# A change to a kernel

A Trainium2 kernel in raw Bass. Each change is traced through the code before it is run; then its result is given, and at the end why.

## The inputs

From the reference program:

~~~python
kernel_name = 'mk_hybrid_d2_jaxref_r8_b94b4c'
~~~

The reference program's inputs, by name, type and shape:

~~~text
L0_attn_a_x: float32 [16, 512, 128]
L0_attn_a_w_qkv: float32 [128, 384]
L0_attn_a_b_qkv: float32 [384]
L0_attn_a_w_out: float32 [128, 128]
L0_attn_a_b_out: float32 [128]
L0_attn_b_wq: float32 [1024, 128]
L0_attn_b_wk: float32 [256, 128]
L0_attn_b_wv: float32 [256, 128]
L0_attn_b_wo: float32 [128, 1024]
L0_attn_b_q_norm_w: float32 [64]
L0_attn_b_k_norm_w: float32 [64]
L0_ffn_W1: float32 [8, 128, 512]
L0_ffn_b1: float32 [8, 512]
L0_ffn_W2: float32 [8, 512, 128]
L0_ffn_b2: float32 [8, 128]
L0_ffn_Wr: float32 [128, 8]
L0_ffn_br: float32 [8]
L1_attn_a_wq: float32 [128, 128]
L1_attn_a_wk: float32 [128, 128]
L1_attn_a_wv: float32 [128, 128]
L1_attn_a_wo: float32 [128, 128]
L1_attn_b_Wq: float32 [128, 128]
L1_attn_b_Wk: float32 [128, 128]
L1_attn_b_Wv: float32 [128, 128]
L1_attn_b_Wb: float32 [128, 4]
L1_attn_b_conv_q: float32 [128, 4]
L1_attn_b_conv_k: float32 [128, 4]
L1_attn_b_conv_v: float32 [128, 4]
L1_attn_b_fir_long: float32 [4, 32, 64]
L1_attn_b_fir_short: float32 [4, 32, 5]
L1_attn_b_W1: float32 [144, 128]
L1_attn_b_b1: float32 [128]
L1_attn_b_W2: float32 [128, 4]
L1_attn_b_b2: float32 [4]
L1_attn_b_log_temp: float32 [4]
L1_attn_b_base_bias: float32 [4, 4]
L1_attn_b_conv_residual_logit: float32 [4]
L1_attn_b_rms_w: float32 [32]
L1_attn_b_Wo: float32 [128, 128]
L1_ffn_W_r: float32 [128, 128]
L1_ffn_W_k: float32 [128, 128]
L1_ffn_W_v: float32 [128, 128]
L1_ffn_mu_r: float32 [128]
L1_ffn_mu_k: float32 [128]
~~~

## The kernel

This version passes the check below. Parts that the changes do not touch are left out, as marked.

~~~python
import concourse.bass as bass
from concourse import mybir
from contextlib import ExitStack
F32 = mybir.dt.float32
BF16 = mybir.dt.bfloat16
ACT = mybir.ActivationFunctionType
ALU = mybir.AluOpType
AX = mybir.AxisListType
P = 128
B, T, C = 16, 512, 128
TPS = T // P
NT = B * TPS
LN_EPS = 1e-5
MASKED = -1e30
class Stage:
# ... lines 16 to 28 left out
    def sb(self, name, shape, dt=F32):
        return self.stack.enter_context(self.nc.sbuf_tensor(f"{self.tag}_{name}", shape, dt))
    def ps(self, name, shape, dt=F32):
        return self.stack.enter_context(self.nc.psum_tensor(f"{self.tag}_{name}", shape, dt))
    def sem(self, name):
        self.sems.append(self.nc.alloc_semaphore(f"{self.tag}_{name}"))
        return self.sems[-1]
# ... lines 36 to 104 left out
H, D = 16, 8
STRIP = 32
PAIRS = H // 2
UNITS = TPS * PAIRS
# ... lines 109 to 113 left out
def attention16(nc, tag, io, X, stats, identity, causal, rope, biased):
    with Stage(nc, tag) as s:
# ... lines 116 to 143 left out
        exp_bank = s.ps("exp_bank", [P, 2, 2, T])
        out_bank = s.ps("out_bank", [P, H // 4, P])
        misc = s.ps("misc", [P, T])
# ... lines 147 to 149 left out
        misc_full, misc_free = s.sem("misc_full"), s.sem("misc_free")
# ... lines 151 to 159 left out
        rec_ready, waited = s.sem("rec_ready"), s.sem("waited")
# ... lines 161 to 166 left out
        uses = early + [(8 * t + 6, ("MAX", t + 1)) for t in range(4)]
        uses += [(8 * t + 10 + k, (what, t)) for t in range(3) for k, what in enumerate(("HEADS", "OT", "Y"))]
        uses = sorted(uses, key=lambda e: e[0]) + [(UNITS, ("HEADS", 3)), (UNITS, ("OT", 3)), (UNITS, ("Y", 3))]
        NM = len(uses)
        first = [e for e in uses if e[1] in [x[1] for x in early] or e[1] == ("MAX", 4)]
        NF = len(first)
        def at(b, n, c):
            return (b + 1) * n + c
        def steps(b, prologue):
            if prologue:
                return [(u, what, NM - NF + j) for j, (u, what) in enumerate(first)]
            return [(u, what, j) for j, (u, what) in enumerate(uses)]
# ... lines 179 to 194 left out
        def _(sp):
# ... lines 196 to 207 left out
            def body(sp, b, par, prologue, half):
                index = {what: j for _, what, j in steps(b, prologue)}
                def rows(t):
# ... lines 211 to 246 left out
        def _(pool):
# ... lines 248 to 264 left out
            def body(pool, b, par, prologue, half):
                index = {what: j for _, what, j in steps(b, prologue)}
# ... lines 267 to 291 left out
        def _(pe):
# ... lines 293 to 312 left out
            def body(pe, b, par, prologue, half):
# ... lines 314 to 317 left out
                def misc_use(what, j):
                    if not (prologue and what == "HT"):
                        pe.wait_ge(misc_free, at(b, NM, j))
                    if what == "HT":
                        pe.wait_ge(hn_ready, b + 2)
                        for t in range(TPS):
                            last = nc.tensor.transpose(misc[:, t * P:(t + 1) * P], hn[:, t, :], identity[:, :])
                    elif what in ("Q", "K", "QS", "KS"):
                        name = {"Q": "q", "K": "k", "QS": "q_swapped", "KS": "k_swapped"}[what]
                        last = nc.tensor.matmul(misc[:, :], w[name][:, :], hT[:, :], start=True, stop=True)
                    elif what == "V":
                        for t in range(TPS):
                            o = misc[:, t * P:(t + 1) * P]
                            last = nc.tensor.matmul(o, hT[:, t * P:(t + 1) * P], w["v"][:, :],
                                                    start=True, stop=not biased)
                            if biased:
                                last = nc.tensor.matmul(o, ones_row[:, :], bias_row[:, 0, :], start=False, stop=True)
                    elif what[0] == "MAX":
                        tt = what[1] % 4
                        pe.wait_ge(max_done, at(b, 2 * UNITS, 2 * u))
                        last = nc.tensor.transpose(misc[0:H, 0:P], M[:, tt % 2, :], identity[:, :])
                    elif what[0] == "HEADS":
                        pe.wait_ge(heads_kept, at(b, TPS, what[1] + 1))
                        for k in range(H // 4):
                            last = nc.tensor.transpose(misc[:, k * P:(k + 1) * P], heads_out[:, k * P:(k + 1) * P],
                                                       identity[:, :])
                    elif what[0] == "OT":
                        last = nc.tensor.transpose(misc[:, 0:P], on[:, :], identity[:, :])
                    else:
                        last = nc.tensor.matmul(misc[:, 0:C], oT[:, :], w["out"][:, :], start=True, stop=not biased)
                        if biased:
                            last = nc.tensor.matmul(misc[:, 0:C], ones_row[:, :], bias_row[:, 1, :],
                                                    start=False, stop=True)
                    last.then_inc(misc_full, 1)
# ... lines 352 to 393 left out
        def _(act):
# ... lines 395 to 403 left out
            def body(act, b, par, prologue, half):
                to = (par + 1) % 2
                for u in units:
                    if not prologue and (u == UNITS or u % PAIRS == 1 and u > 1):
                        keep_heads(b, (u - 1) // PAIRS - (u != UNITS))
                    for _, what, j in [e for e in steps(b, prologue) if e[0] == u]:
                        if what in ("HT", "Q", "K", "QS", "KS", "V") or what[0] in ("MAX", "OT"):
                            act.wait_ge(misc_full, at(b, NM, j + 1))
                        if what == "HT":
                            nc.scalar.activation(hT[:, :], misc[:, :], ACT.Copy).then_inc(misc_free, 1)
                        elif what in ("Q", "K", "QS", "KS"):
# ... lines 415 to 418 left out
                            if biased:
                                nc.scalar.activation(dst, misc[:, :], ACT.Identity,
                                                     bias=bias_col[:, side:side + 1]).then_inc(misc_free, 1)
                            else:
                                nc.scalar.activation(dst, misc[:, :], ACT.Copy).then_inc(misc_free, 1)
                        elif what == "V":
                            if prologue:
                                act.wait_ge(prepared, PREPARED)
                            nc.scalar.activation(V[:, to, :, :, 0:D],
                                                 misc[:, :].rearrange("p (t h d) -> p t h d", t=TPS, d=D),
                                                 ACT.Copy).then_inc(misc_free, 1)
                        elif what[0] == "MAX":
# ... lines 431 to 434 left out
                            nc.scalar.activation(MT[:, tt % 2, :], misc[0:H, 0:P], ACT.Copy, scale=-1.0)\
                                .then_inc(misc_free, 1)
                        elif what[0] == "OT":
                            nc.scalar.activation(oT[:, :], misc[:, 0:P], ACT.Copy).then_inc(misc_free, 1)
# ... lines 439 to 446 left out
        def _(dve):
            nc.vector.memset(QS[:, :, :, :], 0.0).then_inc(prepared, 1)
            dve.sem_inc(max_done, 2 * (UNITS - LEAD))
            def normalise(b, t):
                heads = misc[:, :].rearrange("p (h d) -> p h d", d=STRIP)
                nc.vector.reciprocal(rec[:, :], heads[:, :, D]).then_inc(rec_ready, 1)
                dve.wait_ge(rec_ready, b * TPS + t + 1)
                nc.vector.tensor_tensor(on[:, :].rearrange("p (h d) -> p h d", d=D), heads[:, :, 0:D],
                                        rec[:, :].unsqueeze(2).to_broadcast([P, H, D]), ALU.mult)\
                    .then_inc(misc_free, 1)
            def body(dve, b, par, prologue, half):
                if not prologue:
                    dve.wait_ge(misc_full, at(b, NM, 0))
# ... lines 460 to 464 left out
                for u in units:
                    for _, what, j in [e for e in steps(b, prologue) if e[0] == u]:
                        if what[0] == "HEADS":
                            dve.wait_ge(misc_full, at(b, NM, j + 1))
                            normalise(b, what[1])
                        if what[0] == "Y":
                            tile = bass.ds(b * TPS + what[1], 1)
                            dve.wait_ge(misc_full, at(b, NM, j + 1))
                            x = X[:, tile, :].rearrange("p o c -> p (o c)")
                            nc.vector.tensor_tensor(x, x, misc[:, 0:C], ALU.add).then_inc(misc_free, 1)
# ... lines 475 to 482 left out
E, FF = 8, 512
# ... lines 484 to 487 left out
def tile_of(x, tile):
    return x[:, bass.ds(tile, 1), :].rearrange("p o c -> p (o c)")
def mixture(nc, tag, io, X, stats, identity, sorted_in, sorted_out):
    with Stage(nc, tag) as s:
# ... lines 492 to 497 left out
        top, total, gate = s.sb("top", [P, NT]), s.sb("total", [P, NT]), s.sb("gate", [P, NT])
        ex = s.sb("ex", [P, NT, E])
        chosen = s.sb("chosen", [P, NT, E], BF16)
        iota_e, iota_k = s.sb("iota_e", [P, E]), s.sb("iota_k", [P, SORTED + SPARE])
        before, ones16 = s.sb("before", [P, P], BF16), s.sb("ones16", [P, P], BF16)
# ... lines 503 to 508 left out
        place = s.sb("place", [P, NT])
# ... lines 510 to 513 left out
        index = s.sb("index", [P, 2, TPS], mybir.dt.int32)
        rows = s.sb("rows", [P, 4, C])
# ... lines 516 to 537 left out
        index_ready, added = s.sem("index_ready"), s.sem("added")
# ... lines 539 to 574 left out
        def _(pool):
# ... lines 576 to 581 left out
            g.memset(before[:, :], 1.0).then_inc(made, 1)
# ... lines 583 to 603 left out
            with pool.Fori(0, B // 2) as i:
                for n in range(2):
                    pool.wait_ge(index_ready, i * 2 + n + 1)
                    pool.sem_inc(waited, 1)
                    pool.wait_ge(added, i * 2 + n + 1)
# ... lines 609 to 615 left out
        def _(pe):
# ... lines 617 to 646 left out
            def turn(k, n4, n2):
                pe.wait_ge(rows_in[n4], 16 * (k[0] + k[1] + 1))
                nc.tensor.transpose(t_bank[:, n2, 0:P], rows[:, n4, :], identity[:, :]).then_inc(rows_turned, 1)
# ... lines 650 to 678 left out
        def _(act):
# ... lines 680 to 688 left out
            nc.scalar.activation(ex[:, :, :], L[:, :, :], ACT.Exp).then_inc(exp_ready, 1)
# ... lines 690 to 711 left out
        def _(dve):
# ... lines 713 to 715 left out
            dve.sem_inc(added, 2)
# ... lines 717 to 746 left out
            v.tensor_tensor(L[:, :, :], L[:, :, :], over_experts(top[:, :]), ALU.subtract).then_inc(shifted_ready, 1)
# ... lines 748 to 770 left out
            v.tensor_tensor(ex[:, :, :], t_bank[:, 0, :].rearrange("p (t e) -> p t e", e=E),
                            over_tiles(base[:, :]), ALU.add).then_inc(places_kept, 1)
# ... lines 773 to 782 left out
            def rows_and_places(b, n):
                v.tensor_copy(index[:, n, :], place_int[:, bass.ds(b * TPS, TPS)]).then_inc(step, 1)
# ... lines 785 to 792 left out
            def fetch(k, n4):
                e = dve.value_load(expert_int[0:1, bass.ds(k, 1)], min_val=0, max_val=E - 1)
                v.tensor_copy(own[:, n4, :], tile_of(experts, e))
                v.tensor_copy(own_b2[:, n4, :], tile_of(b2, e)).then_inc(own_ready, 1)
# ... lines 797 to 806 left out
            def place_of(b, n):
                v.tensor_copy(index[:, n, :], place_int[:, bass.ds(b * TPS, TPS)]).then_inc(index_ready, 1)
# ... lines 809 to 811 left out
            with dve.Fori(0, B // 2) as i:
                for n in range(2):
# ... lines 814 to 820 left out
                    last.then_inc(added, 1)
                    place_of(b + 2, n)
def channel_mix(nc, tag, io, X, stats, identity):
    with Stage(nc, tag) as s:
# ... lines 825 to 839 left out
        k_done, relu_done, squares_ready = s.sem("k_done"), s.sem("relu_done_2"), s.sem("squares_ready")
        r_done, gate_ready = s.sem("r_done_2"), s.sem("gate_ready_2")
        y_done, product_ready, added = s.sem("y_done_2"), s.sem("product_ready"), s.sem("added_2")
# ... lines 843 to 845 left out
        def _(sp):
            for n in "rkv":
                sp.dma_start(w[n][:, :], io[f"w_{n}"]).then_inc(loaded, 16)
# ... lines 849 to 862 left out
        def _(pe):
# ... lines 864 to 873 left out
            with pe.Fori(0, B // 2) as i:
                for n in range(2):
# ... lines 876 to 888 left out
                    pe.wait_ge(squares_ready, b + 1)
                    pe.wait_ge(added, b + 1)
# ... lines 891 to 895 left out
        def _(act):
# ... lines 897 to 901 left out
            with act.Fori(0, B // 2) as i:
                for n in range(2):
# ... lines 904 to 908 left out
                    nc.scalar.activation(squared[:, n, :], act_k[:, n, :], ACT.Square).then_inc(squares_ready, 1)
                    act.wait_ge(r_done, b + 3)
                    act.wait_ge(added, b + 1)
# ... lines 912 to 917 left out
        def _(dve):
            dve.sem_inc(mixed, 2)
            dve.sem_inc(added, 2)
# ... lines 921 to 928 left out
            with dve.Fori(0, B // 2) as i:
                for n in range(2):
# ... lines 931 to 945 left out
                    nc.vector.tensor_tensor(x, x, product[:, n, :], ALU.add).then_inc(added, 1)
QH, KVH, HD, WINDOW = 16, 4, 64, 64
REP = QH // KVH
NORMED = QH + KVH
RMS_EPS = 1e-6
G_UNITS = TPS * KVH
G_LEAD = KVH + 1
BAND = P + WINDOW
def window_attention(nc, tag, io, X, stats, identity):
    with Stage(nc, tag) as s:
        wq, wkv, wo = s.sb("wq", [P, QH * HD]), s.sb("wkv", [P, 2 * KVH * HD]), s.sb("wo", [P, 8, C])
        norm_w = s.sb("norm_w", [P, 2])
        ident16 = s.sb("ident16", [P, P], BF16)
        mask_qk = s.sb("mask_qk", [P, BAND], BF16)
        mask_kq = s.sb("mask_kq", [P, P], BF16)
        mask_prev = s.sb("mask_prev", [P, WINDOW], BF16)
        select = s.sb("select", [QH, QH, P], BF16)
        hn, hT = s.sb("hn", [P, TPS, C]), s.sb("hT", [P, T])
        raw = s.sb("raw", [P, NORMED, HD])
# ... lines 965 to 971 stand in the diff
        M, MT = s.sb("M", [P, 2, QH]), s.sb("MT", [QH, 2, P], BF16)
        probs, probs_prev = s.sb("probs", [P, 2, REP, P]), s.sb("probs_prev", [P, 2, REP, WINDOW])
# ... lines 974 to 981 stand in the diff
        squares_ready, ssq_ready, rms_step = s.sem("squares_ready"), s.sem("ssq_ready"), s.sem("rms_step")
        rms_ready, scaled_ready = s.sem("rms_ready"), s.sem("scaled_ready")
# ... lines 984 to 1001 stand in the diff
        def at(b, n, c):
# ... lines 1003 to 1009 stand in the diff
            body(eng, -1, 1, True)
            with eng.Fori(0, B // 2) as i:
                body(eng, i * 2, 0, False)
                body(eng, i * 2 + 1, 1, False)
        LOADED, MADE = 16 * 7, 8
        block = s.block()
        @block.sync
        def _(sp):
# ... lines 1018 to 1020 left out
            for j, n in enumerate(("q_norm", "k_norm")):
                for x in range(2):
                    sp.dma_start(norm_w[HD * x:HD * (x + 1), j:j + 1], io[n].unsqueeze(1)).then_inc(loaded, 16)
        @block.gpsimd
        def _(pool):
# ... lines 1026 to 1039 left out
            g.affine_select(out=mask_prev[:, :], in_=mask_prev[:, :], compare_op=ALU.is_gt, fill=MASKED,
                            base=-WINDOW, pattern=[[-1, WINDOW]], channel_multiplier=1).then_inc(made, 1)
            pool.wait_ge(made_step, 6)
            g.affine_select(out=mask_qk[:, :], in_=mask_qk[:, :], compare_op=ALU.is_ge, fill=MASKED, base=WINDOW,
                            pattern=[[-1, BAND]], channel_multiplier=1).then_inc(made, 1)
            g.affine_select(out=mask_kq[:, :], in_=mask_kq[:, :], compare_op=ALU.is_gt, fill=MASKED, base=WINDOW,
                            pattern=[[-1, P]], channel_multiplier=1).then_inc(made, 1)
            pool.wait_ge(loaded, LOADED)
            g.tensor_tensor(norm_w[:, 0:1], norm_w[:, 0:1], norm_w[:, 1:2], ALU.mult).then_inc(made, 1)
# ... lines 1049 to 1055 stand in the diff
                    pool.sem_inc(waited, 1)
                    g.tensor_scalar(rms[:, :], ssq[:, :], 1.0 / HD, RMS_EPS, ALU.mult, ALU.add).then_inc(rms_step, 1)
# ... lines 1058 to 1064 stand in the diff
                    g.tensor_copy(KT16[:, to, :, t * P:(t + 1) * P], KT[:, to, :, t * P:(t + 1) * P])\
                     .then_inc(cast_ready, 1)
            pairs_of(body, pool)
        @block.tensor
        def _(pe):
            pe.sem_inc(misc_full, NM - NF)
            pe.sem_inc(max_scores, 2 * (G_UNITS - G_LEAD))
            pe.sem_inc(scores, G_UNITS)
            pe.sem_inc(pv_done, G_UNITS)
            pe.wait_ge(loaded, LOADED)
            pe.wait_ge(made, MADE)
            def pv(b, par, u):
                t, g = u // KVH, u % KVH
                pe.wait_ge(exp_done, at(b, G_UNITS, u + 1))
                pe.wait_ge(norm_ready, at(b, G_UNITS, u))
                for a in range(REP):
                    o = out_bank[:, a * (HD + 1):(a + 1) * (HD + 1)]
                    last = nc.tensor.matmul(o, probs[:, u % 2, a, :], V[:, par, t, g, :], start=True, stop=True)
                    if t:
                        last = nc.tensor.matmul(o[0:WINDOW], probs_prev[P - WINDOW:, u % 2, a, :],
                                                V[P - WINDOW:, par, t - 1, g, :], start=False, stop=True,
                                                skip_group_check=True)
                last.then_inc(pv_done, 1)
# ... lines 1088 to 1096 stand in the diff
                            last = nc.tensor.transpose(misc[:, t * P:(t + 1) * P], hn[:, t, :], identity[:, :])
                    elif kind in ("QA", "QB", "KV"):
                        w = {"QA": wq[:, 0:T], "QB": wq[:, T:], "KV": wkv[:, :]}[kind]
                        last = nc.tensor.matmul(misc[:, :], hT[:, t * P:(t + 1) * P], w, start=True, stop=True)
                    elif kind in ("TQA", "TQB", "TK"):
                        if kind == "TQA":
                            pe.wait_ge(scaled_ready, at(b, TPS, t + 1))
# ... lines 1104 to 1110 stand in the diff
                        last = nc.tensor.transpose(misc[0:QH, 0:P], M[:, t % 2, :], identity[:, :])
                    elif kind in ("YT0", "YT1"):
                        pe.wait_ge(norm_ready, at(b, G_UNITS, KVH * (t + 1)))
                        for x in range(4):
                            q = x + (4 if kind == "YT1" else 0)
                            last = nc.tensor.transpose(misc[:, x * P:(x + 1) * P], on[:, q * P:(q + 1) * P],
                                                       identity[:, :])
                    else:
                        for q in range(8):
# ... lines 1120 to 1130 stand in the diff
                        t, g = (n % G_UNITS) // KVH, n % KVH
                        if g == 0:
                            pe.wait_ge(cast_ready, at(b, TPS, t + 1) if n >= G_UNITS else at(b, TPS, 0))
                        rows, i = slice(64 * (g % 2), 64 * (g % 2) + 64), g // 2
                        W, c0 = (BAND, t * P - WINDOW) if t else (P, 0)
                        for half in range(2):
                            if not (prologue and n == G_UNITS):
                                pe.wait_ge(max_done, at(b, 2 * G_UNITS, 2 * u + half - 1))
                            for x in range(2):
                                nc.tensor.matmul(max_bank[:, half, x * W:(x + 1) * W],
                                                 QT16[rows, pb, i, t, 2 * half + x, :],
                                                 KT16[rows, pb, i, c0:c0 + W], start=True, stop=True)
                            nc.tensor.matmul(max_bank[:, half, 0:2 * W].rearrange("p (x k) -> p x k", x=2),
                                             ident16[:, :],
# ... lines 1145 to 1156 stand in the diff
                                         QT[rows, par, i, t, :, :].rearrange("p a q -> p (a q)"),
                                         start=True, stop=True)
                        nc.tensor.matmul(o.rearrange("p (a q) -> p a q", a=REP), ident16[:, :],
                                         mask_kq[:, :].unsqueeze(1).to_broadcast([P, REP, P]),
                                         start=False, stop=True, skip_group_check=True)
                        for a in range(REP):
                            oa = exp_bank[:, u % 2, a * P:(a + 1) * P]
                            last = nc.tensor.matmul(oa, select[:, REP * g + a, :], MT[:, t % 2, :],
# ... lines 1165 to 1195 stand in the diff
                        elif kind in ("QA", "QB", "KV"):
                            if kind == "QA" and not (prologue and t == 0):
                                act.wait_ge(scaled_ready, at(b, TPS, t))
                            h0, nh = {"QA": (0, 8), "QB": (8, 8), "KV": (16, 4)}[kind]
                            flat = lambda x: x[:, h0:h0 + nh, :].rearrange("p h d -> p (h d)")
                            nc.scalar.activation(flat(raw), misc[:, 0:nh * HD], ACT.Copy)
                            last = nc.scalar.activation(flat(squares), misc[:, 0:nh * HD], ACT.Square)
                            if kind == "KV":
                                last.then_inc(squares_ready, 1)
                                last = nc.scalar.activation(V[:, to, t, :, 0:HD],
                                                            misc[:, KVH * HD:].rearrange("p (h d) -> p h d", d=HD),
                                                            ACT.Copy)
                        elif kind in ("TQA", "TQB"):
                            last = nc.scalar.activation(QT[:, to, 0 if kind == "TQA" else 1, t, :, :]
                                                        .rearrange("p a q -> p (a q)"), misc[:, :], ACT.Copy)
                        elif kind == "TK":
                            last = nc.scalar.activation(KT[:, to, :, t * P:(t + 1) * P],
                                                        misc[:, 0:2 * P].rearrange("p (i k) -> p i k", i=2),
                                                        ACT.Identity, scale=norm_w[:, 0:1])
                        elif kind == "MAX":
                            last = nc.scalar.activation(MT[:, t % 2, :], misc[0:QH, 0:P], ACT.Copy, scale=-1.0)
                        else:
                            q0 = 0 if kind == "YT0" else 4
# ... lines 1219 to 1224 stand in the diff
                        act.wait_ge(pv_done, at(b, G_UNITS, u - 1))
                        last = nc.scalar.activation(probs[:, u % 2, :, :].rearrange("p a q -> p (a q)"),
# ... lines 1227 to 1242 stand in the diff
                o = out_bank[:, 0:REP * (HD + 1)].rearrange("p (a d) -> p a d", a=REP)
# ... lines 1244 to 1251 stand in the diff
            def body(dve, b, par, prologue):
                if not prologue:
                    dve.wait_ge(misc_full, at(b, NM, 0))
                for t in range(TPS):
                    tile = (b + 1) * TPS + t
                    last = v.tensor_scalar(hn[:, t, :], tile_of(X, tile), stats[:, bass.ds(tile, 1), 0],
                                           stats[:, bass.ds(tile, 1), 1], ALU.subtract, ALU.mult)
                last.then_inc(hn_ready, 1)
# ... lines 1260 to 1270 stand in the diff
                        W = BAND if t else P
                        for half in range(2):
                            dve.wait_ge(max_scores, at(b, 2 * G_UNITS, 2 * u + half + 1))
                            h = REP * g + 2 * half
# ... lines 1275 to 1292 stand in the diff
DH, DK = 4, 32
TAPS = 4
QKV = 3 * C
L2_EPS = 1e-6
REACH = 2 * P
FILTER_PAD = 3 * P
CH_GROUP = 8
def delta_inputs(nc, tag, io, X, stats, identity, v_all, beta, qk_dram):
    with Stage(nc, tag) as s:
# ... lines 1302 to 1316 left out
        squares_ready, ssq_ready = s.sem("squares_ready"), s.sem("ssq_ready")
# ... lines 1318 to 1337 left out
        def _(pool):
# ... lines 1339 to 1343 left out
            with pool.Fori(0, B // 2) as i:
                for n in range(2):
                    b = i * 2 + n
                    pool.wait_ge(silu_done, b + 2)
                    g.tensor_tensor(squares[:, :, :], qk[:, n, :, :], qk[:, n, :, :], ALU.mult)\
                     .then_inc(squares_ready, 1)
                    pool.wait_ge(ssq_ready, b + 1)
                    pool.sem_inc(waited, 1)
                    g.tensor_scalar(scale[:, :], ssq[:, :], L2_EPS, None, ALU.add).then_inc(scale_step, 1)
# ... lines 1353 to 1403 left out
        def _(dve):
# ... lines 1405 to 1417 left out
            with dve.Fori(0, B // 2) as i:
                for n in range(2):
# ... lines 1420 to 1425 left out
                    dve.wait_ge(squares_ready, b + 1)
# ... lines 1427 to 1434 left out
def long_filters(nc, tag, io, v_all, filtered):
    groups = C // CH_GROUP
    HALF = B * (TPS + 1) // 2
    with Stage(nc, tag) as s:
# ... lines 1439 to 1449 left out
        def _(sp):
            def load(g, n):
                for j, name in enumerate(("short", "long")):
                    rows = io[name]
# ... lines 1454 to 1523 left out
def delta_rule(nc, tag, io, identity, v_all, beta, qk_dram, delta_dram):
    LEVELS = 7
    NL = LEVELS - 1
    with Stage(nc, tag) as s:
# ... lines 1528 to 1533 left out
        X, XT, AT = s.sb("X", [P, 2, DH, P]), s.sb("XT", [P, 2, DH, P]), s.sb("AT", [P, 2, DH, P])
        local = s.sb("local", [P, 2, DH, P])
        Y = s.sb("Y", [P, 2, DH, P])
        R, U = s.sb("R", [P, C]), s.sb("U", [P, C])
        S, dS = s.sb("S", [P, C]), s.sb("dS", [P, C])
# ... lines 1539 to 1545 left out
        scaled, turns_done, turned_kept = s.sem("scaled"), s.sem("turns_done"), s.sem("turned_kept_1")
# ... lines 1547 to 1582 left out
        def _(pool):
# ... lines 1584 to 1592 left out
            def body(i, b, n):
                for t in range(TPS):
# ... lines 1595 to 1603 left out
                    g.tensor_tensor(heads(vb[:, m, :]), heads(vt), w, ALU.mult).then_inc(scaled, 1)
# ... lines 1605 to 1613 left out
        def _(pe):
            pe.sem_inc(s_done, 1)
            pe.wait_ge(made, MADE)
            def body(i, b, n):
                def first(t):
                    m = t % 2
                    c = b * TPS + t
                    pe.wait_ge(scaled, c + 1)
# ... lines 1622 to 1629 left out
                    for h in range(DH):
                        rows = slice(DK * h, DK * h + DK)
# ... lines 1632 to 1712 left out
        def _(dve):
# ... lines 1714 to 1723 left out
            def body(i, b, n):
                dve.wait_ge(s_done, b * TPS + 1)
                v.memset(S[:, :], 0.0).then_inc(s_kept, 1)
                for t0 in (0, 2):
# ... lines 1728 to 1749 left out
                    for t in (t0, t0 + 1):
# ... lines 1751 to 1753 left out
                        if t < TPS - 1:
# ... lines 1755 to 1758 left out
                            v.tensor_tensor(S[:, :], S[:, :], dS[:, :], ALU.add).then_inc(s_kept, 1)
            pairs(body, dve)
SOURCES = 4
KINDS = 4
FLOOR = 0.05
SUM_EPS = 1e-5
def gated_sum(nc, tag, io, X, stats, identity, v_all, filtered, delta_dram):
    TH = TPS * DH
    with Stage(nc, tag) as s:
# ... lines 1768 to 1774 left out
        half = s.sb("half", [P, TH * SOURCES])
# ... lines 1776 to 1784 left out
        logits, top = s.sb("logits", [P, TH, SOURCES]), s.sb("top", [P, TH])
# ... lines 1786 to 1795 left out
        centred, squares_ready = s.sem("centred"), s.sem("squares_ready")
# ... lines 1797 to 1801 left out
        ms_ready, rms_step, rms_ready = s.sem("ms_ready"), s.sem("rms_step"), s.sem("rms_ready")
        waited = s.sem("waited")
        floor_done, on_step, on_ready, added = s.sem("floor_done"), s.sem("on_step"), s.sem("on_ready"), s.sem("added")
# ... lines 1805 to 1820 left out
        def kind(n, k):
# ... lines 1822 to 1886 left out
        def _(pe):
            pe.wait_ge(loaded, LOADED)
            pe.wait_ge(made, MADE)
            def body(i, b, n, ahead):
# ... lines 1891 to 1900 left out
                for h in range(DH):
                    rows = slice(DK * h, DK * h + SOURCES * KINDS)
# ... lines 1903 to 2063 left out
        X = s.sb("X", [P, NT + TPS, C])
# ... lines 2065 to 2104 left out
    which = (np.arange(C) % D) // 2
# ... lines 2106 to 2138 left out
def kernel(**inputs):
# ... lines 2140 to 2144 left out
    io = {k[3:-5]: nc.dram_tensor(k, v.shape, _mybir.dt.from_np(v.dtype), kind="ExternalInput").ap()
          for k, v in arrays.items()}
    io["out"] = nc.dram_tensor("out_0_dram", (B, T, C), F32, kind="ExternalOutput").ap()
# ... lines 2148 to 2150 left out
~~~

## The check

Each version is built for the chip and then run in the instruction-level simulator with its race detector on. The run must end, and the outputs must be finite and agree with the reference within bounds. A version can fail by a data race, a semaphore race, a deadlock, NaN or inf, wrong values, a read of memory that it has not written, or a refusal by the build. The simulator fills memory that was never written with NaN and refuses most reads of bytes that still belong to an earlier tile. The race detector takes semaphore waits and drains, with what follows from them, as order. Queue order serves between TensorE's matmuls and transposes, except in the row-tile case below; on another engine it does not order a compute instruction's write after an earlier compute instruction's read, whatever the distance. It also counts as data races, when nothing orders them, two engines on one PSUM bank and 32-partition quadrant, reads included; two matmuls from different row tiles of one tiling mode into one bank and quadrant; and two Pool instructions in which different Q7 cores both read or both write the same 16 partitions, the cores being counted from each operand's start partition. A wait on an engine's compute instruction covers its earlier compute instructions. Most reads of SBUF or PSUM bytes last written under another tensor's name are refused, padding included.

## Change 1, to the kernel above

~~~diff
--- before.py
+++ after.py
@@ -965,7 +965,7 @@
         squares = s.sb("squares", [P, NORMED, HD])
         ssq, rms = s.sb("ssq", [P, NORMED]), s.sb("rms", [P, NORMED])
         minus_half = s.sb("minus_half", [P, NORMED])
-        scaled = s.sb("scaled", [P, NORMED, HD])
+        scaled = s.sb("scaled", [P, 2, NORMED, HD])
         QT, KT = s.sb("QT", [P, 2, 2, TPS, REP, P]), s.sb("KT", [P, 2, 2, T])
         QT16, KT16 = s.sb("QT16", [P, 2, 2, TPS, REP, P], BF16), s.sb("KT16", [P, 2, 2, T], BF16)
         V = s.sb("V", [P, 2, TPS, KVH, HD + 1])
@@ -974,8 +974,8 @@
         rec = s.sb("rec", [P, REP])
         on, yT = s.sb("on", [P, QH * HD]), s.sb("yT", [P, 8, P])
         max_bank = s.ps("max_bank", [P, 2, T])
-        exp_bank, prev_bank = s.ps("exp_bank", [P, 2, T]), s.ps("prev_bank", [P, 2, T])
-        out_bank, misc = s.ps("out_bank", [P, T]), s.ps("misc", [P, T])
+        exp_bank, prev_bank = s.ps("exp_bank", [P, 2, T]), s.ps("prev_bank", [P, T])
+        out_bank, banks = s.ps("out_bank", [P, T]), s.ps("banks", [P, 2, T])
         loaded, made, made_step = s.sem("weights_loaded"), s.sem("constants_made"), s.sem("made_step")
         hn_ready = s.sem("hn_ready")
         misc_full, misc_free = s.sem("misc_full"), s.sem("misc_free")
@@ -984,18 +984,19 @@
         cast_ready = s.sem("cast_ready")
         max_scores, max_done = s.sem("max_scores"), s.sem("max_done")
         scores, exp_done, pv_done = s.sem("scores"), s.sem("exp_done"), s.sem("pv_done")
-        rec_ready, norm_ready = s.sem("rec_ready"), s.sem("norm_ready")
+        rec_ready, norm_ready, added = s.sem("rec_ready"), s.sem("norm_ready"), s.sem("added")
         waited = s.sem("waited")
-        uses = [(0, ("HT",))]
+        uses = [((0, 0), ("HT",))]
         for t in range(TPS):
-            at_u = 4 * t + (1 if t == 0 else 0)
-            uses += [(at_u, ("QA", t)), (at_u, ("QB", t)), (4 * t + 1, ("KV", t))]
-            uses += [(4 * t + 3, (x, t)) for x in ("TQA", "TQB", "TK")]
-            uses += [(4 * t + 3, ("MAX", t + 1))]
-        for t in range(3):
-            uses += [(4 * t + 5, ("YT0", t)), (4 * t + 5, ("YT1", t)), (4 * t + 6, ("OUT", t))]
-        uses = sorted(uses, key=lambda e: e[0]) + [(G_UNITS, (x, 3)) for x in ("YT0", "YT1", "OUT")]
-        NM = len(uses)
+            raw_at = [(0, 1), (0, 2), (1, 0)] if t == 0 else [(3 * t, x) for x in range(3)]
+            uses += list(zip(raw_at, (("QA", t), ("QB", t), ("KV", t))))
+            uses += [((3 * t + 4, x), (what, t)) for x, what in enumerate(("TQA", "TQB", "TK"))]
+            uses += [((4 * t + 3, 0), ("MAX", t + 1))]
+        for t in range(TPS):
+            after = [(4 * t + 5, 0), (4 * t + 5, 1), (4 * t + 6, 1)] if t < 3 else [(G_UNITS, 0)] * 3
+            uses += list(zip(after, (("YT0", t), ("YT1", t), ("OUT", t))))
+        uses.sort(key=lambda e: e[0])
+        NM, NA = len(uses), len(uses) - TPS
         early = ("HT", "QA", "QB", "KV", "TQA", "TQB", "TK")
         first = [e for e in uses if e[1][0] in early or e[1] == ("MAX", 4)]
         NF = len(first)
@@ -1003,7 +1004,15 @@
             return (b + 1) * n + c
         def steps(prologue):
             chosen = first if prologue else uses
-            return [(u, what, NM - len(chosen) + j) for j, (u, what) in enumerate(chosen)]
+            found, a = [], NA - NF if prologue else 0
+            for j, (place, what) in enumerate(chosen):
+                found.append((place, what, NM - len(chosen) + j, a))
+                a += what[0] != "OUT"
+            return found
+        def released(prologue, what):
+            return {w: a + 1 for _, w, _, a in steps(prologue)}[what]
+        def filled(prologue, what):
+            return {w: j + 1 for _, w, j, _ in steps(prologue)}[what]
         def in_body(u, prologue):
             return u < G_UNITS and (not prologue or u + G_LEAD >= G_UNITS)
         def pairs_of(body, eng):
@@ -1049,7 +1058,6 @@
             pool.wait_ge(made, MADE)
             def body(pool, b, par, prologue):
                 to = (par + 1) % 2
-                index = {what: j for _, what, j in steps(prologue)}
                 for t in range(TPS):
                     n = at(b, TPS, t)
                     pool.wait_ge(ssq_ready, n + 1)
@@ -1058,7 +1066,7 @@
                     pool.wait_ge(rms_step, n + 1)
                     pool.sem_inc(waited, 1)
                     g.tensor_tensor(rms[:, :], rms[:, :], minus_half[:, :], ALU.pow).then_inc(rms_ready, 1)
-                    pool.wait_ge(misc_free, at(b, NM, index["TK", t] + 1))
+                    pool.wait_ge(misc_free, at(b, NA, released(prologue, ("TK", t))))
                     pool.sem_inc(waited, 1)
                     for i in range(2):
                         g.tensor_copy(QT16[:, to, i, t, :, :], QT[:, to, i, t, :, :])
@@ -1088,9 +1096,19 @@
             def body(pe, b, par, prologue):
                 to = (par + 1) % 2
                 def misc_use(u, what, j):
-                    if not (prologue and what[0] == "HT"):
-                        pe.wait_ge(misc_free, at(b, NM, j))
+                    known = {j_: (w_, a_) for _, w_, j_, a_ in steps(prologue)}
+                    if j - 2 in known:
+                        before, a = known[j - 2]
+                        if before[0] == "OUT":
+                            pe.wait_ge(added, at(b, TPS, before[1] + 1))
+                        else:
+                            pe.wait_ge(misc_free, at(b, NA, a + 1))
+                    elif not prologue:
+                        pe.wait_ge(misc_free, at(b, NA, 0))
+                        if j == 0:
+                            pe.wait_ge(added, at(b, TPS, 0))
                     kind, t = what[0], what[-1]
+                    misc = banks[:, j % 2, :]
                     if kind == "HT":
                         pe.wait_ge(hn_ready, b + 2)
                         for t in range(TPS):
@@ -1104,7 +1122,7 @@
                         h0 = {"TQA": 0, "TQB": 8, "TK": 16}[kind]
                         for x in range(2 if kind == "TK" else 4):
                             last = nc.tensor.transpose(misc[:, x * P:(x + 1) * P],
-                                                       scaled[:, h0 + 2 * x:h0 + 2 * x + 2, :]
+                                                       scaled[:, t % 2, h0 + 2 * x:h0 + 2 * x + 2, :]
                                                        .rearrange("p h d -> p (h d)"), identity[:, :])
                     elif kind == "MAX":
                         pe.wait_ge(max_done, at(b, 2 * G_UNITS, 2 * u))
@@ -1120,11 +1138,13 @@
                             last = nc.tensor.matmul(misc[:, 0:C], yT[:, q, :], wo[:, q, :],
                                                     start=(q == 0), stop=(q == 7))
                     last.then_inc(misc_full, 1)
+                def misc_uses(u, place):
+                    for _, what, j, _ in [e for e in steps(prologue) if e[0] == (u, place)]:
+                        misc_use(u, what, j)
                 for u in range(G_UNITS + 1):
                     if u == G_UNITS and not prologue:
                         pv(b, par, G_UNITS - 1)
-                    for _, what, j in [e for e in steps(prologue) if e[0] == u]:
-                        misc_use(u, what, j)
+                    misc_uses(u, 0)
                     if in_body(u, prologue):
                         n = u + G_LEAD
                         pb = to if n >= G_UNITS else par
@@ -1145,12 +1165,13 @@
                                              mask_qk[:, BAND - W:].unsqueeze(1).to_broadcast([P, 2, W]),
                                              start=False, stop=True, skip_group_check=True)\
                               .then_inc(max_scores, 1)
+                    misc_uses(u, 1)
                     if u < G_UNITS and not prologue:
                         t, g = u // KVH, u % KVH
                         rows, i = slice(64 * (g % 2), 64 * (g % 2) + 64), g // 2
                         if g == 0:
-                            j = {w_: j_ for _, w_, j_ in steps(False)}["MAX", t if t else 4]
-                            pe.wait_ge(misc_free, at(b, NM, j + 1) if t else at(b, NM, j + 1 - NM))
+                            if t:
+                                pe.wait_ge(misc_free, at(b, NA, released(False, ("MAX", t))))
                         pe.wait_ge(exp_done, at(b, G_UNITS, u - 1))
                         o = exp_bank[:, u % 2, :]
                         nc.tensor.matmul(o, KT[rows, par, i, t * P:(t + 1) * P],
@@ -1165,31 +1186,34 @@
                                                     start=False, stop=True, skip_group_check=True)
                         if t:
                             top = slice(P - WINDOW, P)
-                            nc.tensor.matmul(prev_bank[top, u % 2, 0:REP * WINDOW],
+                            nc.tensor.matmul(prev_bank[rows, 0:REP * WINDOW],
                                              KT[rows, par, i, t * P - WINDOW:t * P],
                                              QT[rows, par, i, t, :, 0:WINDOW], start=True, stop=True)
-                            nc.tensor.matmul(prev_bank[top, u % 2, 0:REP * WINDOW]
+                            nc.tensor.matmul(prev_bank[rows, 0:REP * WINDOW]
                                              .rearrange("p (a q) -> p a q", a=REP), ident16[:, top],
                                              mask_prev[:, :].unsqueeze(1).to_broadcast([P, REP, WINDOW]),
                                              start=False, stop=True, skip_group_check=True)
                             for a in range(REP):
-                                oa = prev_bank[top, u % 2, a * WINDOW:(a + 1) * WINDOW]
+                                oa = prev_bank[rows, a * WINDOW:(a + 1) * WINDOW]
                                 last = nc.tensor.matmul(oa, select[:, REP * g + a, 0:WINDOW], MT[:, t % 2, 0:WINDOW],
                                                         start=False, stop=True, skip_group_check=True)
                         last.then_inc(scores, 1)
                         if u >= 1:
                             pv(b, par, u - 1)
+                    misc_uses(u, 2)
             pairs_of(body, pe)
         @block.scalar
         def _(act):
-            act.sem_inc(misc_free, NM - NF)
+            act.sem_inc(misc_free, NA - NF)
             act.sem_inc(exp_done, G_UNITS)
             act.wait_ge(made, MADE)
             def body(act, b, par, prologue):
                 to = (par + 1) % 2
-                for u in range(G_UNITS + 1):
-                    for _, what, j in [e for e in steps(prologue) if e[0] == u and e[1][0] != "OUT"]:
+                def misc_uses(u, places):
+                    for _, what, j, _ in [e for e in steps(prologue)
+                                          if e[0][0] == u and e[0][1] in places and e[1][0] != "OUT"]:
                         kind, t = what[0], what[-1]
+                        misc = banks[:, j % 2, :]
                         act.wait_ge(misc_full, at(b, NM, j + 1))
                         if kind == "HT":
                             last = nc.scalar.activation(hT[:, :], misc[:, :], ACT.Copy)
@@ -1219,6 +1243,8 @@
                             last = nc.scalar.activation(yT[:, q0:q0 + 4, :].rearrange("p q n -> p (q n)"),
                                                         misc[:, :], ACT.Copy)
                         last.then_inc(misc_free, 1)
+                for u in range(G_UNITS + 1):
+                    misc_uses(u, (0, 1))
                     if u < G_UNITS and not prologue:
                         t = u // KVH
                         act.wait_ge(scores, at(b, G_UNITS, u + 1))
@@ -1227,16 +1253,19 @@
                                                     exp_bank[:, u % 2, :], ACT.Exp, scale=HD ** -0.5)
                         if t:
                             top = slice(P - WINDOW, P)
+                            half = slice(64 * (u % 2), 64 * (u % 2) + 64)
                             last = nc.scalar.activation(probs_prev[top, u % 2, :, :].rearrange("p a q -> p (a q)"),
-                                                        prev_bank[top, u % 2, 0:REP * WINDOW], ACT.Exp,
+                                                        prev_bank[half, 0:REP * WINDOW], ACT.Exp,
                                                         scale=HD ** -0.5)
                         last.then_inc(exp_done, 1)
+                    misc_uses(u, (2,))
             pairs_of(body, act)
         @block.vector
         def _(dve):
             v = nc.vector
             dve.sem_inc(max_done, 2 * (G_UNITS - G_LEAD))
             dve.sem_inc(norm_ready, G_UNITS)
+            dve.sem_inc(added, TPS)
             def normalise(b, u):
                 g = u % KVH
                 dve.wait_ge(pv_done, at(b, G_UNITS, u + 1))
@@ -1244,8 +1273,7 @@
                 v.reciprocal(rec[:, :], o[:, :, HD]).then_inc(rec_ready, 1)
                 dve.wait_ge(rec_ready, b * G_UNITS + u + 1)
                 if g == 0 and u:
-                    j = {w_: j_ for _, w_, j_ in steps(False)}["YT1", u // KVH - 1]
-                    dve.wait_ge(misc_full, at(b, NM, j + 1))
+                    dve.wait_ge(misc_full, at(b, NM, filled(False, ("YT1", u // KVH - 1))))
                 n = REP * HD
                 v.tensor_tensor(on[:, g * n:(g + 1) * n].rearrange("p (a d) -> p a d", a=REP), o[:, :, 0:HD],
                                 rec[:, :].unsqueeze(2).to_broadcast([P, REP, HD]), ALU.mult).then_inc(norm_ready, 1)
@@ -1260,11 +1288,6 @@
                 for u in range(G_UNITS + 1):
                     if u == G_UNITS and not prologue:
                         normalise(b, G_UNITS - 1)
-                    for _, what, j in [e for e in steps(prologue) if e[0] == u and e[1][0] == "OUT"]:
-                        tile = b * TPS + what[1]
-                        dve.wait_ge(misc_full, at(b, NM, j + 1))
-                        v.tensor_tensor(tile_of(X, tile), tile_of(X, tile), misc[:, 0:C], ALU.add)\
-                         .then_inc(misc_free, 1)
                     if in_body(u, prologue):
                         n = (u + G_LEAD) % G_UNITS
                         t, g = n // KVH, n % KVH
@@ -1275,18 +1298,22 @@
                             v.reduce_max(M[:, t % 2, h:h + 2],
                                          max_bank[:, half, 0:2 * W].rearrange("p (x w) -> p x w", x=2), AX.X)\
                              .then_inc(max_done, 1)
+                    for _, what, j, _ in [e for e in steps(prologue) if e[0][0] == u and e[1][0] == "OUT"]:
+                        tile = b * TPS + what[1]
+                        dve.wait_ge(misc_full, at(b, NM, j + 1))
+                        v.tensor_tensor(tile_of(X, tile), tile_of(X, tile), banks[:, j % 2, 0:C], ALU.add)\
+                         .then_inc(added, 1)
                     if u < G_UNITS and not prologue and u >= 1:
                         normalise(b, u - 1)
-                    if u % 4 == 2:
-                        t = u // 4
-                        n = at(b, TPS, t)
-                        dve.wait_ge(squares_ready, n + 1)
+                    if u % 3 == 1 and u // 3 < TPS:
+                        dve.wait_ge(squares_ready, at(b, TPS, u // 3 + 1))
                         v.reduce_sum(ssq[:, :], squares[:, :, :], AX.X).then_inc(ssq_ready, 1)
-                        dve.wait_ge(rms_ready, n + 1)
-                        if not (prologue and t == 0):
-                            j = {w_: j_ for _, w_, j_ in steps(prologue)}["TK", (t - 1) % TPS]
-                            dve.wait_ge(misc_full, at(b, NM, j + 1) if t else at(b, NM, j + 1 - NM))
-                        v.tensor_tensor(scaled[:, :, :], raw[:, :, :],
+                    if u % 3 == 2 and u // 3 < TPS:
+                        t = u // 3
+                        dve.wait_ge(rms_ready, at(b, TPS, t + 1))
+                        if t >= 2:
+                            dve.wait_ge(misc_full, at(b, NM, filled(prologue, ("TK", t - 2))))
+                        v.tensor_tensor(scaled[:, t % 2, :, :], raw[:, :, :],
                                         rms[:, :].unsqueeze(2).to_broadcast([P, NORMED, HD]), ALU.mult)\
                          .then_inc(scaled_ready, 1)
             pairs_of(body, dve)
~~~

### Trace

1. Hunks in order.
- SBUF: `scaled` gains a slot dimension.
- PSUM: `prev_bank` goes from two banks to one. `misc` becomes `banks`, two banks.
- A semaphore `added` appears. `uses` is rebuilt with places `(u, x)`, and `NA` counts the uses other than OUT.
- `steps` returns four-tuples. `released` and `filled` are new.
- Pool waits for TK through `released`.
- PE `misc_use` waits for use `j - 2` and takes `banks[:, j % 2, :]`. TQA/TQB/TK read `scaled[:, t % 2]`. Uses are split over three places.
- Score matmuls write `prev_bank[rows]`.
- ACT takes the bank by `j % 2`, counts `misc_free` by `NA`, and reads `prev_bank[half]`.
- DVE adds OUT after the maxima and increments `added`. ssq and scaling move to `u % 3`.

2. Space. PSUM banks are max 2, exp 2, prev 1, out 1 and banks 2, which makes 8. The SBUF growth is 20*64*4 = 5120 bytes per partition. The printed tensors of this stage sum to roughly 120 KiB, and X adds 68*128*4 = 34 KiB, far below the limit.

3. The order of `uses` by hand after the stable sort: 0 HT, 1 QA0, 2 QB0, 3 KV0, 4 MAX1, 5 QA1, 6 QB1, 7 KV1, 8 TQA0, 9 TQB0, 10 TK0, 11 YT0(0), 12 YT1(0), 13 QA2, 14 QB2, 15 OUT0, 16 KV2, 17 TQA1, 18 MAX2, 19 TQB1, 20 TK1, 21 QA3, 22 YT0(1), 23 QB3, 24 YT1(1), 25 KV3, 26 TQA2, 27 TQB2, 28 OUT1, 29 TK2, 30 MAX3, 31 TQA3, 32 YT0(2), 33 TQB3, 34 YT1(2), 35 TK3, 36 OUT2, 37 MAX4, 38 YT0(3), 39 YT1(3), 40 OUT3. So NM = 41, NA = 37 and NF = 1 + 24 + 1 = 26.

4. Do the counts join between prologue and loop? `act.sem_inc(misc_free, NA - NF)` gives 11, and the prologue's 26 releases bring it to 37. Body 0 waits `at(0, 37, 0)` = 37. `dve.sem_inc(added, TPS)` gives 4, and HT in body 0 waits `at(0, 4, 0)` = 4. On `misc_full`, 15 + 26 = 41. The counts agree.

5. Is bank reuse safe although NM is odd? Uses 0 and 1 of a body wait for all 37 releases of the body before, and use 0 also waits for all four `added`. Later uses wait for the release of use j - 2 in the same bank. The banks themselves are guarded.

6. The old wait `pe.wait_ge(misc_free, at(b, NM, j))` did a second job: it covered every earlier evacuation, so the SBUF copy that ACT made from use j - 1 was complete before PE read it. The new wait reaches only j - 2. Which uses read something that use j - 1 produced?

7. QA0 directly follows HT. HT transposes hn into its bank, and ACT then runs `nc.scalar.activation(hT[:, :], misc[:, :], ACT.Copy)` and increments `misc_free`. QA0 runs `nc.tensor.matmul(misc[:, :], hT[:, t * P:(t + 1) * P], w, ...)`. The printed branch for QA/QB/KV has no wait of its own.

Prologue values: HT has j = 15 and QA0 has j = 16. `known` begins at 15, so `j - 2` = 14 is absent, and `elif not prologue` is false. QA0 therefore waits for nothing on `misc_free`.

Between them at u = 0 stands `if in_body(u, prologue)`. With u + 5 = 5 < 16 this is false in the prologue, so no wait comes from there either.

8. What does that matmul read? hT is a tensor of this stage, and its only writer in the printed lines is the ACT copy of HT. That copy waits for `misc_full` at 16, which the last HT transpose raises on completion. PE has QA0 next in its queue with no wait, so it reads hT as soon as the transposes are through, before ACT has passed its semaphore and written. hT holds either NaN or bytes written under an earlier stage's tensor name. The check refuses such a read. Even on a schedule where ACT were quicker, the read and the write are unordered, which is a data race.

9. The loop body repeats it. QA0 has j = 1 and waits `misc_free` at `at(b, 37, 0)`, while HT's release is number 1 of this body. The `max_done` waits between them follow DVE's maxima and say nothing of the HT copy. There the bytes are the previous item's hT, a race. QB0 with j = 2 waits for HT and is ordered.

10. OUT3 is a second case. It has j = 40 and waits for use 38, YT0(3). It reads all eight blocks of `yT`, and blocks 4 to 7 come from YT1(3), use 39. Nothing printed orders that copy before the read. OUT0 waits for use 13, OUT1 for 26 and OUT2 for 34, each at or past its YT1, so those three are covered.

11. The single `prev_bank`: g % 2 equals u % 2, so `rows` and `half` agree. Even units use partitions 0-63 and odd units 64-127. PE at u waits `exp_done` up to u - 2, the previous user of that half, while ACT may read the other half. Those are different quadrants, which the Trainium skill's PSUM page states may be accessed at the same time. KT's row tile 0 writes only quadrants 0 and 1, and row tile 64 only 2 and 3, so no two row tiles of that mode meet.

12. `scaled[t % 2]`: t = 2 and 3 wait for `filled` of TK0 and TK1. t = 0 and 1 are covered in the loop by DVE's wait `misc_full` at `at(b, NM, 0)`. QA of the next tile waits `scaled_ready` before overwriting raw. This closes.

13. Deadlock: `scaled` for tile 0 is made at u = 2, TQA0 stands at (4, 0), tile 1's rms needs TK0 at (4, 2), and DVE asks for it at u = 5. MAX2 at u = 7 needs maxima through u = 6. No cycle shows.

14. Weighing. The build should accept the version. The first fault met is QA0 in the prologue, which reads hT before its first write on the natural schedule. At that moment ACT has not yet written, so the refused read should come before the detector can pair it with a write. A data race on the same bytes is the alternative report, and OUT3 would come later. The forecast is failure by a read of unwritten or foreign bytes.

Verdict before the run: it reads memory that it has not written, or goes out of bounds (chance of passing: 3 in 100).

### Result

The version failed with a data race.

~~~text
RaceCondition: Single-core race (core 0)
WRITE(l2_hT) without proper synchronization with prior op READ(l2_hT) which is PE instruction #9853, but this WRITE is only synchronized with PE instructions through #9852.
Prior Instruction I-6009 :  PE Matmult out=[dt.float32@l2_banks_set:[[1024, 128], [1, 512]]] in=[dt.float32@l2_wq_set:[[1024, 128], [1, 512]], dt.float32@l2_hT_set:[[512, 128], [1, 128]]] start_tensor_calc=True stop_tensor_calc=True tile_size=(128, 128) tile_position=(0, 0)  update:S[l2_misc_full]++1
Current Instruction I-7812 : ACT Activation wait:S[l2_misc_full]>=16 out=[dt.float32@l2_hT_set:[[512, 128], [1, 512]]] in=[dt.float32@l2_banks_set+512:[[1024, 128], [1, 512]], 0, 1, 0] func=ActivationFunctionType.Copy  update:S[l2_misc_free]++1
~~~

## Trying a fix

Steps 7 and 8 found it: the ACT write of l2_hT waits for l2_misc_full>=16, HT's count, while PE #9853 is QA0, unordered with it. A repair must make QA0 wait for HT's release; step 10's OUT3 needs YT1's release likewise.

~~~diff
--- before.py
+++ after.py
@@ -1115,4 +1115,6 @@
                             last = nc.tensor.transpose(misc[:, t * P:(t + 1) * P], hn[:, t, :], identity[:, :])
                     elif kind in ("QA", "QB", "KV"):
+                        if kind == "QA" and t == 0:
+                            pe.wait_ge(misc_free, at(b, NA, released(prologue, ("HT",))))
                         w = {"QA": wq[:, 0:T], "QB": wq[:, T:], "KV": wkv[:, :]}[kind]
                         last = nc.tensor.matmul(misc[:, :], hT[:, t * P:(t + 1) * P], w, start=True, stop=True)
@@ -1135,4 +1137,5 @@
                                                        identity[:, :])
                     else:
+                        pe.wait_ge(misc_free, at(b, NA, released(prologue, ("YT1", t))))
                         for q in range(8):
                             last = nc.tensor.matmul(misc[:, 0:C], yT[:, q, :], wo[:, q, :],
~~~

QA0 now waits for 12 releases in the prologue and 37(b + 1) + 1 in a body, so the hT copy precedes the read. OUT3 waits for YT1(3), so all of yT is written. ACT reaches both copies without needing the waiting matmul, so no cycle arises, and no count or space changes. The remaining risk is a later fault around the shared prev_bank or a left-out line that relied on the old wait. Chance of passing: 87 in 100.

The patched version passed the check.

The pass confirms that the two waits together remove the reported race and that the check finds no later fault behind it; the patched version was not run on a chip. The patch cures the fault and keeps both banks. No run tested the OUT wait alone. For OUT0 to OUT2 it adds no order, since step 10 shows them covered; QA0 gives up only the overlap with HT's copy that was the race.

## Why change 1 failed

The rule that decides is the check's: a read and a write of the same bytes on two engines need an order that semaphore waits or drains give, directly or by what follows from them. Before the change `pe.wait_ge(misc_free, at(b, NM, j))` guarded the bank and the data in `hT` and `yT` together; with two banks the wait for use `j - 2` still guards the bank, but it covers the SBUF copies only through use `j - 2`, not the one made from use `j - 1`.

A chip would be harmed: the Trainium skill's architecture page says that engines run in parallel and synchronize only through semaphores, so QA0 could multiply stale `hT`.

The trace in hindsight. Steps 6 to 8 found the pair, and step 8's alternative was the right outcome. Step 14 ranked it wrongly: "the refused read should come before the detector can pair it with a write". Nothing printed states that a refusal comes before a race report, while the missing order was already certain. Why the read itself was not refused is not shown.

The recount holds: 41 uses, NA = 37, NF = 26, with HT at 15 and QA0 at 16 in the prologue.

Step 10's second fault also stands in the failing code: OUT3 at 40 waited only for use 38, while use 39 fills `yT` blocks 4 to 7. In the patched version OUT waits for `released(prologue, ("YT1", t))`. No run shows that fault alone.

To carry over. When one PSUM buffer becomes two and the wait moves from use j - 1 to j - 2, list every use that reads an SBUF copy made from use j - 1 and check that some wait still orders that copy before the read. Where a missing order is certain, do not rank a refused read above the race unless the order of the reports is known.
